# Token routing, an attention pass and two passes of gated experts

A Trainium2 kernel in raw Bass, and a series of changes to it. Each change is traced through the code, then its result is given.

The kernel handles 16384 tokens of 256 features: `route` scatters token rows into `slots1`, 640 slots for each of 32 experts, and `attention` has a tail of the same kind. `experts` loads an expert's slot rows into `XG`, transposes them on the tensor engine into PSUM banks 0 and 1, and splits them into a high part (`x_hi`, scalar engine) and a low part (`x_lo`, vector engine) in `XS`. Gate and up products fill banks 2 to 5, `HF` and `HS` hold the gated result, and the down products in banks 6 and 7 are added by `y_sum` onto the scaled input that `base` put in `YS`; GpSimd scatters those rows out. `XG`, `YS` and `OIDX` have three slots each, `WS`, `SG`, `HF` and `ID` two. Counted semaphores order the engines, and a `Count` credit granted at the start lets the first waits pass.

## The inputs

The reference program's inputs, by name, type and shape:

~~~text
L0_attn_x: float32 [8, 2048, 256]
L0_attn_W_proj: float32 [1024, 256]
L0_attn_A: float32 [1, 1, 256]
L0_attn_Bp: float32 [1, 256, 1]
L0_attn_D: float32 [1]
L0_attn_W_delta: float32 [256, 256]
L0_attn_b_delta: float32 [256]
L0_ffn_w_router: float32 [256, 32]
L0_ffn_w_gate: float32 [32, 256, 256]
L0_ffn_w_up: float32 [32, 256, 256]
L0_ffn_w_down: float32 [32, 256, 256]
~~~

## The kernel

This version passes the check below. Parts that the changes do not touch are left out, as marked.

~~~python
from contextlib import ExitStack
import concourse.bass as bass
from concourse import mybir
ALU = mybir.AluOpType
ACT = mybir.ActivationFunctionType
AX = mybir.AxisListType.X
F32 = mybir.dt.float32
F32R = mybir.dt.float32r
BF16 = mybir.dt.bfloat16
U32 = mybir.dt.uint32
P = 128
H = 256
HC = H // P
E = 32
F = 256
BATCH, SEQ = 8, 2048
T = BATCH * SEQ
NT = T // P
TB = SEQ // P
CAP = -(-5 * T // (4 * E))
ET = CAP // P
DROP = E * CAP
CH = 2
NC = TB // CH
NU = BATCH * NC
CT = CH * P
EPS = 1e-5
SL = CAP // 2
assert CAP % P == 0 and SL >= 256 and SL <= 512
R_ID, R_A, R_B, R_G = H, H + 1, H + 2, H + 3
RW = H + 4
BIG = 3 << 20
XR = 3
NQ4 = NT // 4
PASSED = {}
def apart(eng):
    eng.sem_inc(PASSED[eng.engine], 1)
class Count:
    def __init__(self, sem, credit=0):
        self.sem, self.credit = sem, credit
    def at(self, n):
        assert n + self.credit >= 1
        return n + self.credit
    def grant(self, eng):
        eng.sem_inc(self.sem, self.credit)
class Links:
    def __init__(self, sem):
        self.sem, self.n = sem, 0
    def next(self):
        self.n += 1
        return self.n
def macaron(nc, x, w_proj0, w_delta_t, w_c, w_c_t, w_r_t, a_vec, b_vec, d_vec, b_delta,
            w_router, w_gate, w_up, w_down, c_f32, c_bf16, c_u32, out):
    with ExitStack() as ctx:
        names = [0]
        def sb(shape, dt=F32, stack=ctx, name="t"):
            names[0] += 1
            return stack.enter_context(nc.sbuf_tensor(f"{name}_{names[0]}", shape, dt))
        def sem(name):
            names[0] += 1
            return ctx.enter_context(nc.semaphore(f"{name}_{names[0]}"))
# ... lines 62 to 65 left out
        x1_rows = nc.dram_tensor("x1_rows", [T, H], F32, kind="Internal").ap()
        slots1 = nc.dram_tensor("slots1", [DROP, RW], F32, kind="Internal").ap()
        slots2 = nc.dram_tensor("slots2", [DROP, RW], F32, kind="Internal").ap()
        ps = ctx.enter_context(nc.psum_tensor("ps", [P, 8, 512], F32))
        NF = 128 + 32 + 8 + ET
        CF = sb([P, NF], name="cf")
        CB = sb([P, 256], BF16, name="cb")
        TOK = sb([P, NT], U32, name="tok")
        WR = sb([P, HC, E], name="wr")
        WA = sb([P, 8, H], F32R, name="wa")
        EMPTY = sb([P, E, ET], U32, name="empty")
        FR = 10
        NFILL = DROP // (P * FR)
        ZERO = sb([P, FR * RW], name="zero")
        zeroed = sem("zeroed")
        filled = [sem(f"filled{k}") for k in range(2)]
        IDENT = CF[:, 0:128]
        REV = CF[:, 128:160]
        NHALF = CF[:, 160:168]
        PLACE = CF[:, 168:168 + ET]
        TRI = CB[:, 0:128]
        ONES = CB[:, 128:256]
# ... lines 88 to 91 left out
        class Stream:
            X = sb([P, XR, TB, H], F32, name="x")
            SLOTS = 4 * XR
            loaded = [sem(f"x_in{k}") for k in range(4 * XR)]
            stored = [sem(f"x_out{k}") for k in range(4 * XR)]
            def __init__(self, turn, src, dst):
                self.first = turn * NQ4
                self.src = src.rearrange("(q j p) d -> q p j d", p=P, j=4)
# ... lines 100 to 105 left out
            def quarter(self, q):
                return self.X[:, (q + self.first) // 4 % XR, 4 * (q % 4):4 * (q % 4) + 4, :]
            def load(self, sp, q):
                use, slot = divmod(q + self.first, self.SLOTS)
                if use:
                    sp.wait_ge(self.stored[slot], 16 * use)
                sp.dma_start(self.quarter(q), self.src[q]).then_inc(self.loaded[slot], 16)
            def arrived(self, eng, q):
                use, slot = divmod(q + self.first, self.SLOTS)
                eng.wait_ge(self.loaded[slot], 16 * (use + 1))
            def store(self, sp, q, based):
                sp.wait_ge(based.sem, based.at(2 * q + 2))
                sp.dma_start(self.dst[q], self.quarter(q)).then_inc(self.stored[(q + self.first) % self.SLOTS], 16)
            def all_stored(self, sp):
                for k in range(self.SLOTS):
                    sp.wait_ge(self.stored[k], 16 * len(range(k, self.first + NQ4, self.SLOTS)))
        class Tail:
            def __init__(self, stack, tag, turn_banks, logit_banks, count_bank, groups, stream, slots):
                self.bt, self.bl, self.bc = turn_banks, logit_banks, count_bank
                self.groups, self.stream, self.slots = groups, stream, slots
# ... lines 126 to 166 left out
            def dve_stats(self, dve, n):
                lo = self.groups[self.group_of[n]][0]
                for j in range(CH):
                    ins = dve.bn_stats(self.bs[:, self.group_of[n] % 2, CH * (n - lo) + j, :],
                                       self.stream.tile(CH * n + j))
# ... lines 172 to 180 left out
            def pool_setup(self, pool):
                self.rdone.grant(pool)
            def pool_rstd(self, pool, g):
# ... lines 184 to 186 left out
                if lo % NC == 0:
                    pool.wait_ge(self.ready.sem, self.ready.at(t - 1))
                    pool.wait_ge(self.normed.sem, self.normed.at(NC * (t - 1)))
                    pool.wait_ge(self.based.sem, self.based.at(NC * (t - 1)))
                pool.wait_ge(self.stats.sem, self.stats.at(g + 1))
                apart(pool)
                links = self.pool_links
                nc.gpsimd.tensor_scalar(self.ve[:, r, k], self.mv[:, g % 2, 0:n, 1], EPS, None, ALU.add)
                nc.gpsimd.tensor_scalar(self.mn[:, r, k], self.mv[:, g % 2, 0:n, 0], -1.0, None,
                                        ALU.mult).then_inc(links.sem, 1)
                pool.wait_ge(links.sem, links.next())
                apart(pool)
# ... lines 199 to 202 left out
                nc.gpsimd.tensor_tensor(self.nb[:, r, k], self.mn[:, r, k], self.rb[:, r, k],
                                        ALU.mult).then_inc(self.rdone.sem, 1)
                nc.gpsimd.tensor_scalar(self.s1[:, r, k], self.rb[:, r, k], 0.5, 1.0, ALU.mult, ALU.add)
                pool.wait_ge(self.rdone.sem, self.rdone.at(g + 1))
# ... lines 207 to 209 left out
            def pool_base(self, pool, n):
# ... lines 211 to 214 left out
                for j in range(CH):
                    k = CH * n % TB + j
                    x_t = self.stream.tile(CH * n + j)
# ... lines 218 to 220 left out
            def pool_scatter(self, pool, t, tiles):
                pool.wait_ge(self.ready.sem, self.ready.at(t + 1))
                apart(pool)
                for k in tiles:
                    nc.gpsimd.indirect_dma_start(
                        out=self.slots, out_offset=bass.IndirectOffsetOnAxis(ap=self.slot[:, t % XR, k:k + 1], axis=0),
                        in_=self.xn[:, t % XR, k, :], in_offset=None, bounds_check=DROP - 1, oob_is_err=False,
                    ).then_inc(self.scattered[t % XR], 16)
# ... lines 229 to 234 left out
            def act_norm(self, act, n):
                t = n // NC
                if n % NC == 0 and t >= XR:
                    act.wait_ge(self.scattered[t % XR], 16 * TB * (t // XR))
                act.wait_ge(self.rdone.sem, self.rdone.at(self.group_of[n] + 1))
                apart(act)
                for j in range(CH):
                    k = CH * n % TB + j
                    ins = act.activation(self.xn[:, t % XR, k, 0:H], self.stream.tile(CH * n + j), ACT.Identity,
# ... lines 244 to 250 left out
            def act_base(self, act, n):
# ... lines 252 to 255 left out
                for j in range(CH):
                    k = CH * n % TB + j
                    x_t = self.stream.tile(CH * n + j)
                    ins = act.activation(x_t, x_t, ACT.Identity, bias=self.s2[:, t % 2, k:k + 1],
                                         scale=self.s1[:, t % 2, k:k + 1])
                ins.then_inc(self.based.sem, 1)
            def act_exp(self, act, t):
                act.wait_ge(self.chosen.sem, self.chosen.at(t + 1))
# ... lines 264 to 302 left out
            def dve_empty(self, dve):
                links = self.post_links
                free = self.cand[:].rearrange("p t e -> p (t e)")[:, 0:E * ET].rearrange("p (e k) -> p e k", k=ET)
                dve.wait_ge(self.total, 1)
                dve.tensor_tensor(free, mid(PLACE, E), last(ps[:, self.bc, 0:E], ET), ALU.is_ge).then_inc(links.sem, 1)
                dve.wait_ge(links.sem, links.next())
                dve.tensor_scalar(free, free, float(BIG), None, ALU.mult).then_inc(links.sem, 1)
                dve.wait_ge(links.sem, links.next())
                dve.tensor_copy(EMPTY[:], free)
            def post(self, dve, t, step):
# ... lines 313 to 322 left out
                if step == 1:
                    dve.wait_ge(self.shifted.sem, self.shifted.at(t + 1))
                    dve.scalar_tensor_tensor(self.cand[:], self.d[:], 0.0, mid(REV, TB), ALU.is_ge,
                                             ALU.mult).then_inc(self.chosen.sem, 1)
                    dve.wait_ge(self.chosen.sem, self.chosen.at(t + 1))
                    dve.reduce_max(rr, self.cand[:], AX).then_inc(links.sem, 1)
# ... lines 329 to 340 left out
                if step == 3:
                    dve.wait_ge(self.cnt.sem, self.cnt.at(t + 1))
                    dve.tensor_tensor(self.cand[:], self.oh[:], ct, ALU.mult).then_inc(self.cread.sem, 1)
                    dve.wait_ge(self.cread.sem, self.cread.at(t + 1))
                    dve.reduce_sum(ci, self.cand[:], AX)
                    dve.reduce_sum(self.cr[:], self.oh[:].rearrange("p t e -> p e t"), AX).then_inc(links.sem, 1)
                    dve.wait_ge(links.sem, links.next())
                    dve.tensor_scalar(acc, ci, float(CAP), None, ALU.is_le)
                    dve.scalar_tensor_tensor(t1, rr, float(-CAP), ci, ALU.mult, ALU.add).then_inc(links.sem, 1)
                    dve.tensor_tensor(self.carry[:], self.carry[:], self.cr[:], ALU.add).then_inc(self.carried.sem, 1)
                    dve.wait_ge(links.sem, links.next())
                    dve.scalar_tensor_tensor(t2, t1, float(DROP - 1 - BIG), acc, ALU.add, ALU.mult).then_inc(links.sem, 1)
                    dve.scalar_tensor_tensor(row[:, :, R_G], gt, 0.5, acc, ALU.mult, ALU.mult)
                    dve.wait_ge(links.sem, links.next())
                    dve.tensor_scalar(t1, t2, float(BIG), None, ALU.add).then_inc(links.sem, 1)
                    dve.wait_ge(links.sem, links.next())
                    dve.tensor_copy(self.slot[:, t % XR, :], t1).then_inc(self.ready.sem, 1)
        def fill(sp, k, slots, n):
            rows = slots.rearrange("(n p k) d -> n p (k d)", p=P, k=FR)
            sp.dma_start(rows[n], ZERO[:]).then_inc(filled[k], 16)
        def batches(S, at):
            return [t for t in range(BATCH) if NC * t + at == S]
        def route():
            with ExitStack() as st:
                stream = Stream(0, x, x1_rows)
                groups = []
# ... lines 367 to 370 left out
                LEAD, POST, SCATTER, BASE = 4, 9, 13, 3
# ... lines 372 to 374 left out
                WIN = sb([P, 6, H], F32, st, "win")
                DV = sb([P, 1], F32, st, "dv")
                WT = sb([P, 2, H], F32, st, "wt")
                block = st.enter_context(nc.Block())
                @block.sync
                def _(sp):
                    sp.dma_start(CF[:], c_f32).then_inc(s_const, 16)
                    for q in range(4):
                        stream.load(sp, q)
                    sp.dma_start(CB[:], c_bf16).then_inc(s_const, 16)
                    sp.dma_start(TOK[:], c_u32).then_inc(s_const, 16)
                    sp.dma_start(WR[:], w_router.rearrange("(a p) e -> p a e", p=P)).then_inc(s_const, 16)
                    for k, w in enumerate((w_proj0, w_delta_t, w_r_t)):
                        sp.dma_start(WIN[:, 2 * k:2 * k + 2, :], w.rearrange("(a p) e -> p a e", p=P)).then_inc(s_w, 16)
                    sp.dma_start(DV[:], d_vec.to_broadcast([P, 1])).then_inc(s_w, 16)
                    for q in range(4, 8):
                        stream.load(sp, q)
                    sp.wait_ge(zeroed, 1)
                    for n in range(NFILL):
                        fill(sp, 0, slots1, n)
                        if n % 2 == 1 and n // 2 < 4:
                            stream.load(sp, 8 + n // 2)
                    for q in range(NQ4):
                        stream.store(sp, q, tail.based)
                        if q >= 1 and q - 1 + 4 * XR < NQ4:
                            stream.load(sp, q - 1 + 4 * XR)
                    stream.all_stored(sp)
                @block.gpsimd
                def _(pool):
                    tail.pool_setup(pool)
                    nc.gpsimd.memset(ZERO[:], 0.0).then_inc(zeroed, 1)
                    pool.wait_ge(s_const, 64)
                    for S in range(-LEAD, NU + SCATTER):
                        for g, (lo, hi) in enumerate(groups):
                            if lo - LEAD == S:
                                tail.pool_rstd(pool, g)
                        if S == SCATTER:
                            pool.wait_ge(filled[0], 16 * NFILL)
                        for u in range(NC):
                            for t in batches(S, SCATTER + u):
                                tail.pool_scatter(pool, t, (2 * u, 2 * u + 1))
                    tail.all_scattered(pool)
                @block.scalar
                def _(act):
                    tail.act_setup(act)
                    tail.based.grant(act)
                    for S in range(NU + 12):
                        for t in batches(S, POST + 2):
                            tail.act_exp(act, t)
                        if S < NU:
                            tail.act_norm(act, S)
                        if 0 <= S - 1 < NU:
                            tail.act_evac(act, S - 1)
                        if 0 <= S - BASE < NU:
                            tail.act_base(act, S - BASE)
                @block.vector
                def _(dve):
                    dve.wait_ge(s_const, 64)
                    tail.dve_setup(dve)
                    for S in range(-LEAD, NU + 13):
                        for q in range(4):
                            for t in batches(S, POST + q):
                                tail.post(dve, t, q)
                        for g, (lo, hi) in enumerate(groups):
                            if lo - LEAD == S:
                                for n in range(lo, hi):
                                    if n % 2 == 0:
                                        stream.arrived(dve, n // 2)
                                    tail.dve_stats(dve, n)
                                tail.dve_aggr(dve, g)
                        if S == 2:
                            dve.wait_ge(s_prep, 1)
                            dve.tensor_copy(WT[:], ps[:, 5, :].rearrange("p (a b) -> p a b", a=2)).then_inc(s_prepd, 1)
                            dve.tensor_scalar(WIN[:, 4:6, :], WIN[:, 4:6, :], DV[:, 0:1], None,
                                              ALU.mult).then_inc(s_prepd, 1)
                            dve.wait_ge(s_prepd, 2)
                            dve.tensor_copy(WA[:, 0:2, :], WT[:])
                            dve.tensor_copy(WA[:, 4:6, :], WIN[:, 4:6, :]).then_inc(s_prepd, 1)
                            dve.wait_ge(s_prepd, 3)
                            dve.tensor_tensor(WA[:, 2:4, :], WT[:], WA[:, 0:2, :].bitcast(F32),
                                              ALU.subtract).then_inc(s_prepd, 1)
                            dve.tensor_tensor(WA[:, 6:8, :], WIN[:, 4:6, :], WA[:, 4:6, :].bitcast(F32),
                                              ALU.subtract).then_inc(s_prepd, 1)
                    tail.dve_empty(dve)
                @block.tensor
                def _(pe):
                    pe.wait_ge(s_const, 64)
                    tail.pe_setup(pe)
                    for S in range(NU + 12):
                        if S == 4:
                            pe.wait_ge(s_w, 64)
                            for kh in range(HC):
                                for j in range(HC):
                                    ins = pe.matmul(ps[:, 5, kh * H:(kh + 1) * H], WIN[:, j, kh * P:(kh + 1) * P],
                                                    WIN[:, 2 + j, :], start=(j == 0), stop=(j == HC - 1))
                            ins.then_inc(s_prep, 1)
                        for t in batches(S, POST + 2):
                            tail.pe_count(pe, t)
                        if S < NU:
                            tail.pe_turn(pe, S)
                        if 0 <= S - 1 < NU:
                            tail.pe_logits(pe, S - 1)
                    tail.pe_total(pe)
        NQ = (ET + 1) // 2
        GR, YR = 3, 3
# ... lines 480 to 497 left out
        def experts(turn, slots, rows):
            with ExitStack() as st:
                first, end = turn * E, turn * E + E
                WRAW = sb([P, 6, F], F32, st, "wraw")
                WS = sb([P, 2, 2, 6, F], F32R, st, "ws")
                XG = sb([P, GR, ET, RW], F32, st, "xg")
                XS = sb([P, 2, HC, CAP], F32R, st, "xs")
                SG = sb([P, 2, SL], F32, st, "sg")
                HF = sb([P, 2, SL], F32, st, "hf")
                HS = sb([P, 2, HC, CAP], F32R, st, "hs")
                YS = sb([P, YR, ET, H], F32, st, "ys")
                ID = sb([P, 2, ET], U32, st, "id")
                OIDX = sb([P, YR, ET], U32, st, "oidx")
# ... lines 511 to 513 left out
                def _(sp):
                    views = [w.rearrange("e (a p) f -> e p a f", p=P) for w in (w_gate, w_up, w_down)]
                    slot_rows = slots.rearrange("(e k p) d -> e p k d", p=P, k=ET)
                    def weights(e):
                        sp.wait_ge(wlo.sem, wlo.at(3 * e))
                        for k, v in enumerate(views):
                            sp.dma_start(WRAW[:, 2 * k:2 * k + 2, :], v[e % E]).then_inc(w_in, 16)
                    def slots_in(e):
                        if e >= GR:
                            sp.wait_ge(turned.sem, turned.at(NQ * (e - GR + 1)))
                            sp.wait_ge(based.sem, based.at(e - GR + 1))
                            sp.wait_ge(ysum.sem, ysum.at(NQ * (e - GR + 1)))
                        sp.dma_start(XG[:, e % GR], slot_rows[e % E]).then_inc(xg_in[e % GR], 16)
                    slots_in(first)
                    weights(first)
                    slots_in(first + 1)
                    for e in range(first + 1, end):
                        weights(e)
                        if e + 1 < end:
                            slots_in(e + 1)
                        if turn == 0 and e % 2 == 0 and e // 2 - 1 < NFILL:
                            fill(sp, 1, slots2, e // 2 - 1)
                    if turn == 0:
                        fill(sp, 1, slots2, NFILL - 1)
                        sp.wait_ge(filled[1], 16 * NFILL)
                @block.gpsimd
                def _(pool):
                    def scatter(e):
                        pool.wait_ge(oidx.sem, oidx.at(e + 1))
                        for q in range(NQ):
                            pool.wait_ge(ysum.sem, ysum.at(NQ * e + q + 1))
                            apart(pool)
                            for k in range(2 * q, 2 * q + widths[q] // P):
                                nc.gpsimd.indirect_dma_start(
                                    out=rows, out_offset=bass.IndirectOffsetOnAxis(ap=OIDX[:, e % YR, k:k + 1], axis=0),
                                    in_=YS[:, e % YR, k, :], in_offset=None, bounds_check=T - 1, oob_is_err=False,
                                ).then_inc(y_out[e % YR], 16)
                    for e in range(first, end):
                        scatter(e)
                    for k in range(YR):
                        pool.wait_ge(y_out[k], 16 * ET * len(range(k, end, YR)))
                @block.scalar
                def _(act):
                    def split_w(e, k):
                        if k == 0:
                            act.wait_ge(w_in, e * 48 + 48)
                            act.wait_ge(yd.sem, yd.at(NQ * (e - 1)))
                        act.copy(WS[:, e % 2, 0, 2 * k:2 * k + 2], WRAW[:, 2 * k:2 * k + 2]).then_inc(whi.sem, 1)
                    def x_hi(e, q):
                        act.wait_ge(turned.sem, turned.at(NQ * e + q + 1))
                        if q == 0:
                            act.wait_ge(gu.sem, gu.at(4 * e))
                        o = ps[:, q % 2, :].rearrange("p (a b) -> p a b", a=HC)[:, :, 0:widths[q]]
                        act.copy(XS[:, 0, :, 2 * P * q:2 * P * q + widths[q]], o).then_inc(xhi.sem, 1)
                    def h_hi(e, m):
                        act.wait_ge(hm.sem, hm.at(4 * e + m + 1))
                        if m == 0:
                            act.wait_ge(yd.sem, yd.at(NQ * e))
                        c, f = divmod(m, 2)
                        act.copy(HS[:, 0, f, SL * c:SL * c + SL], HF[:, m % 2, :]).then_inc(hhi.sem, 1)
                    def base(e):
                        act.wait_ge(xg_in[e % GR], 16 * (e // GR + 1))
                        if e >= YR:
                            act.wait_ge(y_out[e % YR], 16 * ET * (e // YR))
                        apart(act)
                        for k in range(ET):
                            ins = act.activation(YS[:, e % YR, k, :], XG[:, e % GR, k, 0:H], ACT.Identity,
                                                 bias=XG[:, e % GR, k, R_B:R_B + 1], scale=XG[:, e % GR, k, R_A:R_A + 1])
                        ins.then_inc(based.sem, 1)
                    nc.scalar.preload_act_table_set("silu_and_others")
                    for k in range(3):
                        split_w(first, k)
                    for q in range(NQ):
                        x_hi(first, q)
                    base(first)
                    for e in range(first, end):
                        more = e + 1 < end
                        for m in range(4):
                            act.wait_ge(gu.sem, gu.at(4 * e + m + 1))
                            act.wait_ge(hm.sem, hm.at(4 * e + m - 1))
                            act.activation(SG[:, m % 2, :], ps[:, 2 + 2 * (m % 2), 0:SL],
                                           ACT.Silu).then_inc(silu.sem, 1)
                            if more and m < 3:
                                split_w(e + 1, m)
                            if more and m == 3:
                                x_hi(e + 1, 0)
                            h_hi(e, m)
                        if more:
                            for q in range(1, NQ):
                                x_hi(e + 1, q)
                            base(e + 1)
                @block.vector
                def _(dve):
                    if turn == 0:
                        for c in (wlo, xlo, hm, hlo, ysum):
                            c.grant(dve)
                    def split_w(e, k):
                        dve.wait_ge(whi.sem, whi.at(3 * e + k + 1))
                        w = slice(2 * k, 2 * k + 2)
                        dve.tensor_tensor(WS[:, e % 2, 1, w], WRAW[:, w], WS[:, e % 2, 0, w].bitcast(F32),
                                          ALU.subtract).then_inc(wlo.sem, 1)
                    def x_lo(e, q):
                        dve.wait_ge(xhi.sem, xhi.at(NQ * e + q + 1))
                        o = ps[:, q % 2, :].rearrange("p (a b) -> p a b", a=HC)[:, :, 0:widths[q]]
                        s = slice(2 * P * q, 2 * P * q + widths[q])
                        dve.tensor_tensor(XS[:, 1, :, s], o, XS[:, 0, :, s].bitcast(F32),
                                          ALU.subtract).then_inc(xlo.sem, 1)
                    def h_lo(e, m):
                        dve.wait_ge(hhi.sem, hhi.at(4 * e + m + 1))
                        c, f = divmod(m, 2)
                        s = slice(SL * c, SL * c + SL)
                        dve.tensor_tensor(HS[:, 1, f, s], HF[:, m % 2, :], HS[:, 0, f, s].bitcast(F32),
                                          ALU.subtract).then_inc(hlo.sem, 1)
                    def out_index(e):
                        dve.wait_ge(xg_in[e % GR], 16 * (e // GR + 1))
                        if e >= YR:
                            dve.wait_ge(y_out[e % YR], 16 * ET * (e // YR))
                        apart(dve)
                        dve.tensor_scalar(ID[:, e % 2, :], XG[:, e % GR, :, R_ID].bitcast(U32), T - 1, None,
                                          ALU.bitwise_and).then_inc(masked.sem, 1)
                        dve.wait_ge(masked.sem, masked.at(e + 1))
                        dve.tensor_tensor(OIDX[:, e % YR, :], ID[:, e % 2, :], EMPTY[:, e % E, :],
                                          ALU.bitwise_or).then_inc(oidx.sem, 1)
                    def y_sum(e, q):
                        dve.wait_ge(yd.sem, yd.at(NQ * e + q + 1))
                        if q == 0:
                            dve.wait_ge(based.sem, based.at(e + 1))
                            apart(dve)
                        for j in range(widths[q] // P):
                            k = 2 * q + j
                            ins = dve.scalar_tensor_tensor(
                                YS[:, e % YR, k, :], ps[:, 6 + (NQ * e + q) % 2, j * H:(j + 1) * H],
                                XG[:, e % GR, k, R_G:R_G + 1], YS[:, e % YR, k, :], ALU.mult, ALU.add)
                        ins.then_inc(ysum.sem, 1)
                    for k in range(3):
                        split_w(first, k)
                    for q in range(NQ):
                        x_lo(first, q)
                    for e in range(first, end):
                        more = e + 1 < end
                        for m in range(4):
                            dve.wait_ge(silu.sem, silu.at(4 * e + m + 1))
                            dve.wait_ge(hlo.sem, hlo.at(4 * e + m - 1))
                            dve.tensor_tensor(HF[:, m % 2, :], ps[:, 3 + 2 * (m % 2), 0:SL], SG[:, m % 2, :],
                                              ALU.mult).then_inc(hm.sem, 1)
                            if m < 3 and more:
                                split_w(e + 1, m)
                            if m == 3:
                                out_index(e)
                            h_lo(e, m)
                        if more:
                            x_lo(e + 1, 0)
                        if more:
                            x_lo(e + 1, 1)
                        y_sum(e, 0)
                        y_sum(e, 1)
                        if more:
                            for q in range(2, NQ):
                                x_lo(e + 1, q)
                        for q in range(2, NQ):
                            y_sum(e, q)
                @block.tensor
                def _(pe):
                    if turn == 0:
                        for c in (gu, yd):
                            c.grant(pe)
                    def turn_in(e, quads):
                        if quads[0] == 0:
                            pe.wait_ge(xg_in[e % GR], 16 * (e // GR + 1))
                        for q in quads:
                            pe.wait_ge(xlo.sem, xlo.at(NQ * e + q - 1))
                            if q == 1:
                                pe.wait_ge(xlo.sem, xlo.at(NQ * e))
                            for j in range(widths[q] // P):
                                for h in range(HC):
                                    o = h * 2 * P + j * P
                                    ins = pe.transpose(ps[:, q % 2, o:o + P],
                                                       XG[:, e % GR, 2 * q + j, h * P:(h + 1) * P], IDENT)
                            ins.then_inc(turned.sem, 1)
                    def product(dst, left, right):
                        terms = [(a, b, k) for k in range(HC) for a, b in ((0, 0), (0, 1), (1, 0))]
                        for n, (a, b, k) in enumerate(terms):
                            ins = pe.matmul(dst, left(a, k), right(b, k), start=(n == 0), stop=(n == len(terms) - 1))
                        return ins
                    turn_in(first, range(NQ))
                    for e in range(first, end):
                        more = e + 1 < end
                        r = e % 2
                        pe.wait_ge(wlo.sem, wlo.at(3 * e + 3))
                        for m in range(4):
                            c, f = divmod(m, 2)
                            pe.wait_ge(xlo.sem, xlo.at(NQ * e + (2, NQ)[c]))
                            pe.wait_ge(hm.sem, hm.at(4 * e + m - 1))
                            for n in range(2):
                                ins = product(
                                    ps[:, 2 + 2 * (m % 2) + n, 0:SL],
                                    lambda a, k: WS[:, r, a, 2 * n + k, f * P:(f + 1) * P],
                                    lambda b, k: XS[:, b, k, SL * c:SL * c + SL],
                                )
                            ins.then_inc(gu.sem, 1)
                        if more:
                            turn_in(e + 1, range(2))
                        for q in range(NQ):
                            if q == 2 and more:
                                turn_in(e + 1, range(2, NQ))
                            pe.wait_ge(hlo.sem, hlo.at(4 * e + 2 * (2 * P * q + widths[q] > SL) + 2))
                            pe.wait_ge(ysum.sem, ysum.at(NQ * e + q - 1))
                            for j in range(widths[q] // P):
                                ins = product(
                                    ps[:, 6 + (NQ * e + q) % 2, j * H:(j + 1) * H],
                                    lambda a, k: HS[:, a, k, (2 * q + j) * P:(2 * q + j + 1) * P],
                                    lambda b, k: WS[:, r, b, 4 + k, :],
                                )
                            ins.then_inc(yd.sem, 1)
        def attention():
            with ExitStack() as st:
                BG, BX, BY, BC = 0, 1, 3, 7
                BZ = (2, 6)
# ... lines 732 to 735 left out
                WC, WCT = s([P, HC, H]), s([P, HC, H])
                VEC = s([P, 6, HC])
                A1, B1, BD, NBD, ABD = (VEC[:, k, :] for k in range(5))
                RA, NA, VEA, MNA = (s([P, 2, TB]) for _ in range(4))
                BSA, MVA = s([P, 2, 4, 6]), s([P, 2, 4, 2])
                XA = s([P, TB, H + 1])
                XS = s([P, 3, 2, HC, CT], F32R)
                AB = s([P, 2, HC, CT])
                CC = s([P, 2, HC, CT])
                YT = s([P, 2, HC, CT])
                DIAG = s([P, 2, 2, HC, P])
                NG = H + 1 + P + 1
                GS = s([P, NG])
                UV = s([P, 2, 5, HC])
# ... lines 750 to 768 left out
                x_added = count("b_x", 1)
                a_links = Links(sem("a_pool"))
                f_links = Links(sem("a_factors"))
                log_links = Links(sem("b_act"))
                block = st.enter_context(nc.Block())
                TURN, DELTA, PLUS, RES, NORM, LOGIT = 0, 1, 2, 3, 6, 7
                A_STATS, A_NORM, GRAM = -10, -8, -7
                POST_AT, COUNT_AT, SCATTER_AT, BASE_AT = (14, 15, 16, 19), 18, 20, 7
                FIRST, LAST = A_STATS, NU + 20
                def at(S, lag):
                    return [S - lag] if 0 <= S - lag < NU else []
                @block.sync
                def _(sp):
                    for q in range(4):
                        stream.load(sp, q)
                    for dst, src in ((WC, w_c), (WCT, w_c_t)):
                        sp.dma_start(dst[:], src.rearrange("(a p) e -> p a e", p=P)).then_inc(s_w, 16)
                    for k, v in enumerate((a_vec, b_vec, b_delta)):
                        sp.dma_start(VEC[:, k, :], v).then_inc(s_w, 16)
                    for q in range(4, 4 * XR):
                        stream.load(sp, q)
                    for q in range(NQ4):
                        stream.store(sp, q, tail.based)
                        if q >= 1 and q - 1 + 4 * XR < NQ4:
                            stream.load(sp, q - 1 + 4 * XR)
                    stream.all_stored(sp)
                @block.gpsimd
                def _(pool):
                    tail.pool_setup(pool)
                    tail.based.grant(pool)
                    rstd.grant(pool)
                    def a_rstd(p):
                        a, r = p // 4, p // 4 % 2
                        if p % 4 == 0:
                            pool.wait_ge(normed.sem, normed.at(NC * (a - 1)))
                        pool.wait_ge(stats.sem, stats.at(p + 1))
                        apart(pool)
                        k = slice(4 * (p % 4), 4 * (p % 4) + 4)
                        nc.gpsimd.tensor_scalar(VEA[:, r, k], MVA[:, p % 2, :, 1], EPS, None, ALU.add)
                        nc.gpsimd.tensor_scalar(MNA[:, r, k], MVA[:, p % 2, :, 0], -1.0, None,
                                                ALU.mult).then_inc(a_links.sem, 1)
                        pool.wait_ge(a_links.sem, a_links.next())
                        apart(pool)
                        nc.gpsimd.tensor_tensor(RA[:, r, k], VEA[:, r, k], NHALF[:, 0:4],
                                                ALU.pow).then_inc(a_links.sem, 1)
                        pool.wait_ge(a_links.sem, a_links.next())
                        apart(pool)
                        nc.gpsimd.tensor_tensor(NA[:, r, k], MNA[:, r, k], RA[:, r, k],
                                                ALU.mult).then_inc(rstd.sem, 1)
                    for S in range(FIRST, LAST + NC):
                        for n in at(S, A_STATS):
                            if n % 2 == 0:
                                a_rstd(n // 2)
                        for u in range(NC):
                            for t in batches(S, SCATTER_AT + u):
                                tail.pool_scatter(pool, t, (2 * u, 2 * u + 1))
                        for n in at(S, BASE_AT):
                            tail.pool_base(pool, n)
                        for n in at(S, RES + 1):
                            if n % 2 == 1:
                                tail.pool_rstd(pool, n // 2)
                    tail.all_scattered(pool)
                @block.scalar
                def _(act):
# ... lines 833 to 838 left out
                    def a_norm(n):
# ... lines 840 to 844 left out
                        for j in range(CH):
                            k = CH * c + j
                            ins = act.activation(XA[:, k, 0:H], stream.tile(CH * n + j), ACT.Identity,
                                                 bias=NA[:, a % 2, k:k + 1], scale=RA[:, a % 2, k:k + 1])
                        ins.then_inc(normed.sem, 1)
                    def x_hi(n):
                        act.wait_ge(b_turned.sem, b_turned.at(n + 1))
                        act.wait_ge(residual_done.sem, residual_done.at(n - 2))
                        act.copy(XS[:, n % 3, 0].rearrange("p a b -> p (a b)"), ps[:, BX, :]).then_inc(x_hi_done.sem, 1)
                    def softplus(n):
# ... lines 855 to 861 left out
                        act.wait_ge(log_links.sem, log_links.next())
                        act.activation(AB[:, n % 2], AB[:, n % 2], ACT.Exp, scale=-1.0).then_inc(log_links.sem, 1)
                        act.wait_ge(log_links.sem, log_links.next())
                        act.activation(AB[:, n % 2], AB[:, n % 2], ACT.Ln, bias=1.0).then_inc(log_done.sem, 1)
                    def d_a(n):
                        act.wait_ge(softplus_done.sem, softplus_done.at(n + 1))
# ... lines 868 to 888 left out
                def _(dve):
# ... lines 890 to 893 left out
                    dve.wait_ge(s_w, 80)
                    dve.tensor_scalar(NBD, BD, -1.0, None, ALU.mult).then_inc(s_set, 1)
                    dve.tensor_tensor(ABD, A1, BD, ALU.mult).then_inc(s_set, 1)
                    dve.wait_ge(s_set, 2)
                    def a_stats(p):
                        stream.arrived(dve, p)
                        for j in range(4):
                            ins = dve.bn_stats(BSA[:, p % 2, j, :], stream.tile(4 * p + j))
# ... lines 902 to 935 left out
                    def x_lo(n):
                        dve.wait_ge(x_hi_done.sem, x_hi_done.at(n + 1))
                        dve.tensor_tensor(XS[:, n % 3, 1].rearrange("p a b -> p (a b)"), ps[:, BX, :],
                                          XS[:, n % 3, 0].bitcast(F32).rearrange("p a b -> p (a b)"),
                                          ALU.subtract).then_inc(x_lo_done.sem, 1)
# ... lines 941 to 955 left out
                    def x_new(n):
                        dve.wait_ge(residual_done.sem, residual_done.at(n + 1))
                        x_t = stream.pair(n).rearrange("p a b -> p (a b)")
                        dve.tensor_tensor(x_t, x_t, ps[:, BY, :], ALU.add).then_inc(x_added.sem, 1)
                    for S in range(FIRST, LAST):
                        for n in at(S, DELTA):
# ... lines 962 to 994 left out
                def _(pe):
# ... lines 996 to 1012 left out
                    def sums(a):
# ... lines 1014 to 1022 left out
                        ins.then_inc(sums_done.sem, 1)
                    def turn(n):
                        pe.wait_ge(normed.sem, normed.at(n + 1))
                        pe.wait_ge(x_lo_done.sem, x_lo_done.at(n))
# ... lines 1027 to 1059 left out
                    for S in range(FIRST, LAST):
# ... lines 1061 to 1066 left out
                        for n in at(S, DELTA):
                            delta(n)
                        for n in at(S, LOGIT):
                            tail.pe_logits(pe, n)
                        for n in at(S, NORM):
                            tail.pe_turn(pe, n)
                        for n in at(S, GRAM):
                            gram(n)
                        for t in batches(S, COUNT_AT):
                            if t + 2 < BATCH:
                                pe.wait_ge(sums_read.sem, sums_read.at(t + 3))
                            tail.pe_count(pe, t)
                    tail.pe_total(pe)
# ... lines 1080 to 1083 left out
_ARRAYS = ["x", "w_proj0", "w_delta_t", "w_c", "w_c_t", "w_r_t", "a_vec", "b_vec", "d_vec", "b_delta",
           "w_router", "w_gate", "w_up", "w_down", "c_f32", "c_bf16", "c_u32"]
def kernel(L0_attn_x, L0_attn_W_proj, L0_attn_A, L0_attn_Bp, L0_attn_D, L0_attn_W_delta, L0_attn_b_delta,
# ... lines 1087 to 1091 left out
    def c(a):
        return np.ascontiguousarray(a)
# ... lines 1094 to 1097 left out
    c_f32 = np.concatenate([np.eye(P, dtype=f), np.tile((E - np.arange(E)).astype(f), (P, 1)),
# ... lines 1099 to 1112 left out
    for name in _ARRAYS:
        a = arrays[name]
        feeds[f"in_{name}"] = a
        args.append(nc.dram_tensor(f"in_{name}", a.shape, mybir.dt.from_np(a.dtype), kind="ExternalInput").ap())
    out = nc.dram_tensor("out", [T, H], F32, kind="ExternalOutput").ap()
# ... lines 1118 to 1121 left out
~~~

## The check

Each version is built for the chip and then run in the instruction-level simulator with its race detector on. The run must end, and the outputs must be finite and agree with the reference within bounds. A version can fail by a data race (a PSUM bank conflict among them), a semaphore race, a deadlock, NaN or inf, wrong values, a read of memory that it has not written, or a refusal by the build. The simulator fills memory that was never written with NaN and refuses most reads of bytes that still belong to an earlier tile.

## Change 1, to the kernel above

~~~diff
--- before.py
+++ after.py
@@ -700,9 +700,9 @@
                         more = e + 1 < end
                         r = e % 2
                         pe.wait_ge(wlo.sem, wlo.at(3 * e + 3))
+                        pe.wait_ge(xlo.sem, xlo.at(NQ * e + NQ))
                         for m in range(4):
                             c, f = divmod(m, 2)
-                            pe.wait_ge(xlo.sem, xlo.at(NQ * e + (2, NQ)[c]))
                             pe.wait_ge(hm.sem, hm.at(4 * e + m - 1))
                             for n in range(2):
                                 ins = product(
~~~

The change makes the tensor engine wait once, before the loop over m, for all NQ `x_lo` parts of expert e, instead of waiting per half inside it. Two things are to be checked: whether `x_lo(e + 1, 2)` can finish without anything the tensor engine issues after the new `xlo` wait, and whether that wait covers every `XS` column the products read.

`NQ` is 3. In iteration e the vector engine issues `x_lo(e + 1, 2)` behind `y_sum(e, 1)` and ahead of `y_sum(e, 2)`. It waits for `x_hi(e + 1, 2)`, and that waits for `turn_in(e + 1, range(2, NQ))`, which the tensor engine issues in iteration e at q = 2. The `yd` product that `y_sum(e, 1)` needs stands just ahead of it, at q = 1. The new wait for expert e + 1 opens iteration e + 1, behind all of these. For the first expert, `turn_in(first, range(NQ))` stands before the loop. The wait therefore needs nothing issued behind it.

The parts of `XS` start at `2 * P * q`, columns 0, 256 and 512 of `CAP` = 640. The products read `SL * c:SL * c + SL`: 0 to 319, then 320 to 639. `x_lo` itself waits for `xhi.at(NQ * e + q + 1)`, so count `NQ * e + NQ` means that high and low values of all three parts are written. Each step m has at least the order that the old waits of 2 and 3 parts gave.

Verdict: it passes the check.

Result: the version passed the check.

## Change 2, to the kernel above

This one passes the check and is taken as given; some later changes start from it.

~~~diff
--- before.py
+++ after.py
@@ -588,16 +588,18 @@
                     base(first)
                     for e in range(first, end):
                         more = e + 1 < end
-                        for m in range(4):
-                            act.wait_ge(gu.sem, gu.at(4 * e + m + 1))
-                            act.wait_ge(hm.sem, hm.at(4 * e + m - 1))
-                            act.activation(SG[:, m % 2, :], ps[:, 2 + 2 * (m % 2), 0:SL],
-                                           ACT.Silu).then_inc(silu.sem, 1)
-                            if more and m < 3:
+                        for m in range(5):
+                            if m < 4:
+                                act.wait_ge(gu.sem, gu.at(4 * e + m + 1))
+                                act.wait_ge(hm.sem, hm.at(4 * e + m - 1))
+                                act.activation(SG[:, m % 2, :], ps[:, 2 + 2 * (m % 2), 0:SL],
+                                               ACT.Silu).then_inc(silu.sem, 1)
+                            if m < 3 and more:
                                 split_w(e + 1, m)
-                            if more and m == 3:
+                            if m == 4 and more:
                                 x_hi(e + 1, 0)
-                            h_hi(e, m)
+                            if m >= 1:
+                                h_hi(e, m - 1)
                         if more:
                             for q in range(1, NQ):
                                 x_hi(e + 1, q)
@@ -651,18 +653,20 @@
                         x_lo(first, q)
                     for e in range(first, end):
                         more = e + 1 < end
-                        for m in range(4):
-                            dve.wait_ge(silu.sem, silu.at(4 * e + m + 1))
-                            dve.wait_ge(hlo.sem, hlo.at(4 * e + m - 1))
-                            dve.tensor_tensor(HF[:, m % 2, :], ps[:, 3 + 2 * (m % 2), 0:SL], SG[:, m % 2, :],
-                                              ALU.mult).then_inc(hm.sem, 1)
+                        for m in range(5):
+                            if m < 4:
+                                dve.wait_ge(silu.sem, silu.at(4 * e + m + 1))
+                                dve.wait_ge(hlo.sem, hlo.at(4 * e + m - 1))
+                                dve.tensor_tensor(HF[:, m % 2, :], ps[:, 3 + 2 * (m % 2), 0:SL], SG[:, m % 2, :],
+                                                  ALU.mult).then_inc(hm.sem, 1)
                             if m < 3 and more:
                                 split_w(e + 1, m)
                             if m == 3:
                                 out_index(e)
-                            h_lo(e, m)
-                        if more:
-                            x_lo(e + 1, 0)
+                            if m == 4 and more:
+                                x_lo(e + 1, 0)
+                            if m >= 1:
+                                h_lo(e, m - 1)
                         if more:
                             x_lo(e + 1, 1)
                         y_sum(e, 0)
@@ -772,7 +776,7 @@
                 log_links = Links(sem("b_act"))
                 block = st.enter_context(nc.Block())
                 TURN, DELTA, PLUS, RES, NORM, LOGIT = 0, 1, 2, 3, 6, 7
-                A_STATS, A_NORM, GRAM = -10, -8, -7
+                A_STATS, A_NORM = -9, -7
                 POST_AT, COUNT_AT, SCATTER_AT, BASE_AT = (14, 15, 16, 19), 18, 20, 7
                 FIRST, LAST = A_STATS, NU + 20
                 def at(S, lag):
@@ -1070,7 +1074,7 @@
                             tail.pe_logits(pe, n)
                         for n in at(S, NORM):
                             tail.pe_turn(pe, n)
-                        for n in at(S, GRAM):
+                        for n in at(S, A_NORM):
                             gram(n)
                         for t in batches(S, COUNT_AT):
                             if t + 2 < BATCH:
~~~

## Change 3, on top of change 2

This one passes the check and is taken as given; some later changes start from it.

~~~diff
--- before.py
+++ after.py
@@ -538,6 +538,16 @@
                         sp.wait_ge(filled[1], 16 * NFILL)
                 @block.gpsimd
                 def _(pool):
+                    def base(e):
+                        pool.wait_ge(xg_in[e % GR], 16 * (e // GR + 1))
+                        if e >= YR:
+                            pool.wait_ge(y_out[e % YR], 16 * ET * (e // YR))
+                        apart(pool)
+                        for k in range(ET):
+                            ins = nc.gpsimd.tensor_scalar(
+                                YS[:, e % YR, k, :], XG[:, e % GR, k, 0:H], XG[:, e % GR, k, R_A:R_A + 1],
+                                XG[:, e % GR, k, R_B:R_B + 1], ALU.mult, ALU.add)
+                        ins.then_inc(based.sem, 1)
                     def scatter(e):
                         pool.wait_ge(oidx.sem, oidx.at(e + 1))
                         for q in range(NQ):
@@ -548,7 +558,10 @@
                                     out=rows, out_offset=bass.IndirectOffsetOnAxis(ap=OIDX[:, e % YR, k:k + 1], axis=0),
                                     in_=YS[:, e % YR, k, :], in_offset=None, bounds_check=T - 1, oob_is_err=False,
                                 ).then_inc(y_out[e % YR], 16)
+                    base(first)
                     for e in range(first, end):
+                        if e + 1 < end:
+                            base(e + 1)
                         scatter(e)
                     for k in range(YR):
                         pool.wait_ge(y_out[k], 16 * ET * len(range(k, end, YR)))
@@ -571,21 +584,11 @@
                             act.wait_ge(yd.sem, yd.at(NQ * e))
                         c, f = divmod(m, 2)
                         act.copy(HS[:, 0, f, SL * c:SL * c + SL], HF[:, m % 2, :]).then_inc(hhi.sem, 1)
-                    def base(e):
-                        act.wait_ge(xg_in[e % GR], 16 * (e // GR + 1))
-                        if e >= YR:
-                            act.wait_ge(y_out[e % YR], 16 * ET * (e // YR))
-                        apart(act)
-                        for k in range(ET):
-                            ins = act.activation(YS[:, e % YR, k, :], XG[:, e % GR, k, 0:H], ACT.Identity,
-                                                 bias=XG[:, e % GR, k, R_B:R_B + 1], scale=XG[:, e % GR, k, R_A:R_A + 1])
-                        ins.then_inc(based.sem, 1)
                     nc.scalar.preload_act_table_set("silu_and_others")
                     for k in range(3):
                         split_w(first, k)
                     for q in range(NQ):
                         x_hi(first, q)
-                    base(first)
                     for e in range(first, end):
                         more = e + 1 < end
                         for m in range(5):
@@ -597,13 +600,13 @@
                             if m < 3 and more:
                                 split_w(e + 1, m)
                             if m == 4 and more:
-                                x_hi(e + 1, 0)
+                                for q in range(2):
+                                    x_hi(e + 1, q)
                             if m >= 1:
                                 h_hi(e, m - 1)
                         if more:
-                            for q in range(1, NQ):
+                            for q in range(2, NQ):
                                 x_hi(e + 1, q)
-                            base(e + 1)
                 @block.vector
                 def _(dve):
                     if turn == 0:
@@ -670,11 +673,10 @@
                         if more:
                             x_lo(e + 1, 1)
                         y_sum(e, 0)
-                        y_sum(e, 1)
                         if more:
                             for q in range(2, NQ):
                                 x_lo(e + 1, q)
-                        for q in range(2, NQ):
+                        for q in range(1, NQ):
                             y_sum(e, q)
                 @block.tensor
                 def _(pe):
@@ -704,9 +706,9 @@
                         more = e + 1 < end
                         r = e % 2
                         pe.wait_ge(wlo.sem, wlo.at(3 * e + 3))
+                        pe.wait_ge(xlo.sem, xlo.at(NQ * e + NQ))
                         for m in range(4):
                             c, f = divmod(m, 2)
-                            pe.wait_ge(xlo.sem, xlo.at(NQ * e + (2, NQ)[c]))
                             pe.wait_ge(hm.sem, hm.at(4 * e + m - 1))
                             for n in range(2):
                                 ins = product(
@@ -718,7 +720,7 @@
                         if more:
                             turn_in(e + 1, range(2))
                         for q in range(NQ):
-                            if q == 2 and more:
+                            if q == 1 and more:
                                 turn_in(e + 1, range(2, NQ))
                             pe.wait_ge(hlo.sem, hlo.at(4 * e + 2 * (2 * P * q + widths[q] > SL) + 2))
                             pe.wait_ge(ysum.sem, ysum.at(NQ * e + q - 1))
~~~

## Change 4, on top of change 3

~~~diff
--- before.py
+++ after.py
@@ -706,9 +706,9 @@
                         more = e + 1 < end
                         r = e % 2
                         pe.wait_ge(wlo.sem, wlo.at(3 * e + 3))
-                        pe.wait_ge(xlo.sem, xlo.at(NQ * e + NQ))
                         for m in range(4):
                             c, f = divmod(m, 2)
+                            pe.wait_ge(xlo.sem, xlo.at(NQ * e + (2, NQ)[c]))
                             pe.wait_ge(hm.sem, hm.at(4 * e + m - 1))
                             for n in range(2):
                                 ins = product(
~~~

The change replaces the tensor engine's single `xlo` wait per expert by one per step m, for two parts in the first half and NQ in the second. Two things are to be checked: whether two `x_lo` parts cover the `XS` columns that half 0 reads, and whether `turn_in(e + 1, range(2))` still overwrites PSUM bank 0 only after `x_lo(e, 2)` has read it.

The parts that `x_lo` writes in `XS` start at columns 0, 256 and 512. Steps m = 0 and 1 have c = 0 and read columns 0 to 319, steps 2 and 3 read 320 to 639. The wait for c = 0 is `NQ * e + 2`, so parts 0 and 1 are complete, high values included, because `x_lo` waits for `xhi` first. Part 2 may still be in flight, but it touches columns from 512 up, so half 0 neither misses a column nor meets a writer. For c = 1 the count is `NQ * e + 3`.

Parts 0 and 2 share bank 0 through `q % 2`. `turn_in(e + 1, range(2))` itself asks `xlo` at q = 0 only for `NQ * (e + 1) - 1`, which leaves out `x_lo(e, 2)`. The wait at m = 2 asks for all three parts, and it stands on the same tensor queue ahead of that `turn_in`. Bank 0 has thus been read before it is overwritten. Everything that `x_lo(e, 2)` needs from the tensor engine, `turn_in` part 2 and `yd` 0 of e - 1 included, was issued in iteration e - 1 or before it, so the later wait cannot stall.

Verdict: it passes the check.

Result: the version passed the check.

## Change 5, on top of change 2

~~~diff
--- before.py
+++ after.py
@@ -597,11 +597,12 @@
                             if m < 3 and more:
                                 split_w(e + 1, m)
                             if m == 4 and more:
-                                x_hi(e + 1, 0)
+                                for q in range(2):
+                                    x_hi(e + 1, q)
                             if m >= 1:
                                 h_hi(e, m - 1)
                         if more:
-                            for q in range(1, NQ):
+                            for q in range(2, NQ):
                                 x_hi(e + 1, q)
                             base(e + 1)
                 @block.vector
@@ -674,7 +675,7 @@
                         if more:
                             for q in range(2, NQ):
                                 x_lo(e + 1, q)
-                        for q in range(2, NQ):
+                        for q in range(1, NQ):
                             y_sum(e, q)
                 @block.tensor
                 def _(pe):
@@ -704,9 +705,9 @@
                         more = e + 1 < end
                         r = e % 2
                         pe.wait_ge(wlo.sem, wlo.at(3 * e + 3))
+                        pe.wait_ge(xlo.sem, xlo.at(NQ * e + NQ))
                         for m in range(4):
                             c, f = divmod(m, 2)
-                            pe.wait_ge(xlo.sem, xlo.at(NQ * e + (2, NQ)[c]))
                             pe.wait_ge(hm.sem, hm.at(4 * e + m - 1))
                             for n in range(2):
                                 ins = product(
@@ -718,7 +719,7 @@
                         if more:
                             turn_in(e + 1, range(2))
                         for q in range(NQ):
-                            if q == 2 and more:
+                            if q == 1 and more:
                                 turn_in(e + 1, range(2, NQ))
                             pe.wait_ge(hlo.sem, hlo.at(4 * e + 2 * (2 * P * q + widths[q] > SL) + 2))
                             pe.wait_ge(ysum.sem, ysum.at(NQ * e + q - 1))
~~~

The change brings `x_hi(e + 1, 1)` and the last `turn_in` forward, hoists the `xlo` wait, and starts the final `y_sum` loop at q = 1. Two things are to be checked: whether the earlier `x_hi` and `turn_in` wait on nothing issued behind them, and whether `y_sum` runs exactly once for each e and q, as `YS` and the `ysum` counts require.

`x_hi(e + 1, 1)` waits for `turned` from `turn_in(e + 1, range(2))`, issued ahead of every `yd` product of e. The `turn_in` now at q = 1 waits for `x_lo(e + 1, 0)`, which stands in vector step 4. Neither needs work behind it, and the hoisted wait asks for `x_lo` parts fed by the previous iteration. The first place holds.

The vector queue keeps the line `y_sum(e, 1)` after `y_sum(e, 0)`, and the loop `for q in range(1, NQ):` issues it again. For e = 0 the order is `y_sum(0, 0)`, `y_sum(0, 1)`, `x_lo(1, 2)`, `y_sum(0, 1)`. The call reads and writes `YS` tiles 2 and 3 in place. For q = 1 its only wait is on `yd`, already met by the first call; `x_lo(1, 2)` depends on `x_lo(1, 0)`, issued before both. No wait covers the first call's write. The Trainium skill's VectorE page says that the drain after an operation does not make a same-engine read-after-write safe, and that AWS's compiler treats one as needing a semaphore.

The product is also added twice and `ysum` rises by 4 per expert against 3, but the unordered read of `YS` comes first.

Verdict: it fails with a data race.

Result: the version failed with a data race.

~~~text
RaceCondition: Single-core race (core 0)
READ(ys_115) without proper synchronization with prior op WRITE(ys_115) which is DVE instruction #458, but this READ is only synchronized with DVE instructions through #454.
Prior Instruction I-5720 : DVE TensorScalarPtr wait:S[e_y_59]>=8 out=[dt.float32@ys_115_set+512:[[3840, 128], [1, 256]]] in=[dt.float32@ps_set+3584:[[4096, 128], [1, 256]], dt.float32@xg_110_set+779:[[3900, 128], [1, 1]], dt.float32@ys_115_set+512:[[3840, 128], [1, 256]]] op0=AluOpType.mult reverse0=False op1=AluOpType.add reverse1=False apply_transpose=False is_tensor_scalar_addr=False is_scalar_tensor_tensor=True is_tensor_tensor_scan=False negate_second_output=False 
[cut]
~~~

## Change 6, on top of change 3

~~~diff
--- before.py
+++ after.py
@@ -584,29 +584,37 @@
                             act.wait_ge(yd.sem, yd.at(NQ * e))
                         c, f = divmod(m, 2)
                         act.copy(HS[:, 0, f, SL * c:SL * c + SL], HF[:, m % 2, :]).then_inc(hhi.sem, 1)
+                    def base(e):
+                        act.wait_ge(xg_in[e % GR], 16 * (e // GR + 1))
+                        if e >= YR:
+                            act.wait_ge(y_out[e % YR], 16 * ET * (e // YR))
+                        apart(act)
+                        for k in range(ET):
+                            ins = act.activation(YS[:, e % YR, k, :], XG[:, e % GR, k, 0:H], ACT.Identity,
+                                                 bias=XG[:, e % GR, k, R_B:R_B + 1], scale=XG[:, e % GR, k, R_A:R_A + 1])
+                        ins.then_inc(based.sem, 1)
                     nc.scalar.preload_act_table_set("silu_and_others")
                     for k in range(3):
                         split_w(first, k)
                     for q in range(NQ):
                         x_hi(first, q)
+                    base(first)
                     for e in range(first, end):
                         more = e + 1 < end
-                        for m in range(5):
-                            if m < 4:
-                                act.wait_ge(gu.sem, gu.at(4 * e + m + 1))
-                                act.wait_ge(hm.sem, hm.at(4 * e + m - 1))
-                                act.activation(SG[:, m % 2, :], ps[:, 2 + 2 * (m % 2), 0:SL],
-                                               ACT.Silu).then_inc(silu.sem, 1)
-                            if m < 3 and more:
+                        for m in range(4):
+                            act.wait_ge(gu.sem, gu.at(4 * e + m + 1))
+                            act.wait_ge(hm.sem, hm.at(4 * e + m - 1))
+                            act.activation(SG[:, m % 2, :], ps[:, 2 + 2 * (m % 2), 0:SL],
+                                           ACT.Silu).then_inc(silu.sem, 1)
+                            if more and m < 3:
                                 split_w(e + 1, m)
-                            if m == 4 and more:
-                                for q in range(2):
-                                    x_hi(e + 1, q)
-                            if m >= 1:
-                                h_hi(e, m - 1)
+                            if more and m == 3:
+                                x_hi(e + 1, 0)
+                            h_hi(e, m)
                         if more:
-                            for q in range(2, NQ):
+                            for q in range(1, NQ):
                                 x_hi(e + 1, q)
+                            base(e + 1)
                 @block.vector
                 def _(dve):
                     if turn == 0:
~~~

The change gives the scalar engine a `base` function with its calls, and returns its loop to four steps with `h_hi(e, m)` in step m. Two things are to be checked: whether `base` is issued by exactly one engine per expert, as `YS` and the `based` counts require, and whether the scalar order of `x_hi` and `h_hi` fits the vector engine's five-step order without deadlock.

GpSimd keeps `base(first)` and `base(e + 1)` from the version it starts from, and the scalar engine now issues the same calls. For expert 0 both write `YS[:, 0, k, :]` for all five k. Each waits only for `xg_in[0]` to reach 16, since `if e >= YR:` skips the `y_out` wait. The scalar engine's earlier waits in the pass are on `w_in`, `yd`, `turned` and `gu`, raised by DMA and the tensor engine; none follows from GpSimd's `base`. `based` is raised by both and awaited by neither before writing. The scalar write of `YS` tile 0 therefore has no order against GpSimd's write of the same bytes, and this is a data race.

Two increments per expert also make `based.at(e + 1)` pass too early for `y_sum` and `slots_in`. That acts later; the two writes of expert 0 clash first.

The orders of the loops do fit. `h_hi(e, m)` needs the `HF` write of step m, and that write needs the Silu of step m, just ahead on the scalar queue, and `h_lo(e, m - 2)`, whose `h_hi` ran two scalar steps earlier. No circle forms, so the race is what decides.

Verdict: it fails with a data race.

Result: the version failed with a data race.

~~~text
RaceCondition: Single-core race (core 0)
WRITE(ys_115) without proper synchronization with prior op WRITE(ys_115) which is Pool instruction #255, but this WRITE is only synchronized with Pool instructions through #254.
Prior Instruction I-3643 :  PL TensorScalarPtr out=[dt.float32@ys_115_set:[[3840, 128], [1, 256]]] in=[dt.float32@xg_110_set:[[3900, 128], [1, 256]], dt.float32@xg_110_set+257:[[3900, 128], [1, 1]], dt.float32@xg_110_set+258:[[3900, 128], [1, 1]]] op0=AluOpType.mult reverse0=False op1=AluOpType.add reverse1=False apply_transpose=False is_tensor_scalar_addr=False is_scalar_tensor_tensor=False is_tensor_tensor_scan=False negate_second_output=False 
[cut]
~~~

## Change 7, on top of change 3

~~~diff
--- before.py
+++ after.py
@@ -538,16 +538,6 @@
                         sp.wait_ge(filled[1], 16 * NFILL)
                 @block.gpsimd
                 def _(pool):
-                    def base(e):
-                        pool.wait_ge(xg_in[e % GR], 16 * (e // GR + 1))
-                        if e >= YR:
-                            pool.wait_ge(y_out[e % YR], 16 * ET * (e // YR))
-                        apart(pool)
-                        for k in range(ET):
-                            ins = nc.gpsimd.tensor_scalar(
-                                YS[:, e % YR, k, :], XG[:, e % GR, k, 0:H], XG[:, e % GR, k, R_A:R_A + 1],
-                                XG[:, e % GR, k, R_B:R_B + 1], ALU.mult, ALU.add)
-                        ins.then_inc(based.sem, 1)
                     def scatter(e):
                         pool.wait_ge(oidx.sem, oidx.at(e + 1))
                         for q in range(NQ):
@@ -558,10 +548,7 @@
                                     out=rows, out_offset=bass.IndirectOffsetOnAxis(ap=OIDX[:, e % YR, k:k + 1], axis=0),
                                     in_=YS[:, e % YR, k, :], in_offset=None, bounds_check=T - 1, oob_is_err=False,
                                 ).then_inc(y_out[e % YR], 16)
-                    base(first)
                     for e in range(first, end):
-                        if e + 1 < end:
-                            base(e + 1)
                         scatter(e)
                     for k in range(YR):
                         pool.wait_ge(y_out[k], 16 * ET * len(range(k, end, YR)))
@@ -584,11 +571,21 @@
                             act.wait_ge(yd.sem, yd.at(NQ * e))
                         c, f = divmod(m, 2)
                         act.copy(HS[:, 0, f, SL * c:SL * c + SL], HF[:, m % 2, :]).then_inc(hhi.sem, 1)
+                    def base(e):
+                        act.wait_ge(xg_in[e % GR], 16 * (e // GR + 1))
+                        if e >= YR:
+                            act.wait_ge(y_out[e % YR], 16 * ET * (e // YR))
+                        apart(act)
+                        for k in range(ET):
+                            ins = act.activation(YS[:, e % YR, k, :], XG[:, e % GR, k, 0:H], ACT.Identity,
+                                                 bias=XG[:, e % GR, k, R_B:R_B + 1], scale=XG[:, e % GR, k, R_A:R_A + 1])
+                        ins.then_inc(based.sem, 1)
                     nc.scalar.preload_act_table_set("silu_and_others")
                     for k in range(3):
                         split_w(first, k)
                     for q in range(NQ):
                         x_hi(first, q)
+                    base(first)
                     for e in range(first, end):
                         more = e + 1 < end
                         for m in range(5):
@@ -607,6 +604,7 @@
                         if more:
                             for q in range(2, NQ):
                                 x_hi(e + 1, q)
+                            base(e + 1)
                 @block.vector
                 def _(dve):
                     if turn == 0:
~~~

The change moves `base` from GpSimd back to the scalar engine, after the last `x_hi(e + 1, q)`, and leaves the other engines' order as it is. Two things are to be checked: whether `base` runs once per expert with `based` raised before `y_sum(e, 0)` needs it, and whether the scalar engine's waits on `turned` and `y_out` depend on nothing it issues later.

GpSimd no longer issues `base`, and the scalar engine issues `base(first)` once and `base(e + 1)` at the end of iteration e while `more` holds: one call and one `based` increment per expert. `y_sum(e, 0)` waits for `based.at(e + 1)`, so for `base(e)`, issued in scalar iteration e - 1 or before the loop. The later `y_sum(e, q)` follow it on the vector queue. `YS` has one writer before the sum, and it is finished first.

`base(e + 1)` stands behind `x_hi(e + 1, 2)`, which needs `turn_in(e + 1, range(2, NQ))`. That comes after `yd` 0 of e, and so needs `h_lo(e, 1)` and `x_lo(e + 1, 0)`, whose scalar halves are issued in steps 2 and 4, ahead of it. The `y_out` wait counts 80 for each earlier expert in the slot, the newest being `scatter(e - 2)`. That needs `oidx` and `ysum` of e - 2, hence `base(e - 2)` and scalar work of iteration e - 2. No wait reaches later scalar work, so the queue runs on.

Verdict: it passes the check.

Result: the version passed the check.
